# A change to a kernel

A Trainium2 kernel in Tile for eight cores. Each change is traced through the code before it is run; then its result is given, and at the end why.

## The inputs

From the reference program:

~~~python
kernel_name = 'mk_conv_preact_d2_conv_nchw256_c8e142'
~~~

The reference program's inputs, by name, type and shape, before any split over the cores:

~~~text
x: bfloat16 [8, 256, 96, 96]
L0_conv_w1: bfloat16 [256, 256]
L0_conv_b1: bfloat16 [256]
L0_conv_w2: bfloat16 [256, 256]
L0_conv_b2: bfloat16 [256]
L0_conv_w3: bfloat16 [256, 256]
L0_conv_b3: bfloat16 [256]
L0_conv_w_out: bfloat16 [256, 256]
L0_conv_temperature: bfloat16 [8, 1, 1]
L1_conv_Wq: bfloat16 [32, 256]
L1_conv_bq: bfloat16 [32]
L1_conv_Wk: bfloat16 [32, 256]
L1_conv_bk: bfloat16 [32]
L1_conv_Wv: bfloat16 [256, 256]
L1_conv_bv: bfloat16 [256]
~~~

## The kernel

This version passes the check below. Parts that the changes do not touch are left out, as marked.

~~~python
import math
import concourse.bass as bass
from concourse import mybir
from concourse.libnrt import PhysicalAddress, get_dma_mask_from_physical, logical_to_physical_core_id
from concourse.masks import make_block_diagonal, make_identity
AF = mybir.ActivationFunctionType
OP = mybir.AluOpType
AX = mybir.AxisListType
BF = mybir.dt.bfloat16
F32 = mybir.dt.float32
ET = mybir.EngineType
B, C, H, W = 8, 256, 96, 96
N = H * W
NC = 8
NS = N // NC
NT = NS // 128
CH = 384
NCH = NS // CH
QW = NS // 4
GN = 8 * N
RW = H // NC
BW = 1024 + 8
LAND = 3
PI = math.pi
GROUPS = [list(range(8))]
SYNC = mybir.DependencyInfo(mybir.DependencyClass.Sync, mybir.DependencyReason.DATA)
def input_shard_spec():
    return {}
def kernel(tc, ins, outs):
# ... lines 30 to 32 left out
    PE, ACT, DVE, POOL, SP = nc.tensor, nc.scalar, nc.vector, nc.gpsimd, nc.sync
    pid_s = nc.sync.partition_id()
    pid_a = nc.scalar.partition_id()
    pid_v = nc.vector.partition_id()
    def bc(ap, shape):
        return ap.to_broadcast(shape)
    const = tc.sbuf_pool(name="const", bufs=1)
    with const as cp:
        W1 = cp.tile([128, 2, 256], BF, name="W1")
        W2 = cp.tile([128, 2, 256], BF, name="W2")
        W3 = cp.tile([128, 2, 256], BF, name="W3")
        WO = cp.tile([128, 2, 256], BF, name="WO")
        WV = cp.tile([128, 2, 256], BF, name="WV")
        WQ = cp.tile([32, 256], BF, name="WQ")
        WK = cp.tile([32, 256], BF, name="WK")
        rows = cp.tile([1, 4 * 256 + 64 + 8], BF, name="rows")
        xs = cp.tile([128, B, 2, NS], BF, name="xs")
        xh = cp.tile([128, B, 8, 2, RW * RW], BF, name="xh")
        sxa = cp.tile([128, 8, B, 2, RW], BF, name="sxa")
        gath = cp.tile([128, 8, BW], BF, name="gath")
        psA = tc.psum_pool(name="psA", bufs=1)
        sbA = tc.sbuf_pool(name="sbA", bufs=1)
        with psA as pa, sbA as sa:
            X = sa.tile([128, 2, H, W], BF, name="X")
# ... lines 57 to 59 left out
            hi = [(84, 96), (72, 84), (60, 72), None]
            def ld(r, eng):
                src = xb if eng is SP else xb2
                for j in range(2):
                    eng.dma_start(out=X[:, j, r[0]:r[1], :], in_=src[:, j, r[0]:r[1], :])
# ... lines 65 to 90 left out
            ident = cp.tile([128, 128], BF, name="ident")
            make_identity(nc, ident[:])
            identf = cp.tile([128, 128], F32, name="identf")
            DVE.tensor_copy(identf[:], ident[:])
            ones = cp.tile([128, 128], BF, name="ones")
            DVE.memset(ones[:], 1.0)
            onesf = cp.tile([1, 1], F32, name="onesf")
            DVE.memset(onesf[:], 1.0)
            g8 = cp.tile([128, 128], F32, name="g8")
            make_block_diagonal(nc, g8[:], 8)
            bd32 = cp.tile([128, 128], F32, name="bd32")
            make_block_diagonal(nc, bd32[:], 32)
            negm = cp.tile([128, 128], F32, name="negm")
            DVE.tensor_scalar(negm[:], bd32[:], -1.0, 1e30, OP.add, OP.mult)
            def itile(pool_, shape, name, pattern, base, mul, mask=None):
                ti = sa.tile(shape, mybir.dt.int32, name=name + "i")
                POOL.iota(ti[:], pattern=pattern, base=base, channel_multiplier=mul)
                if mask:
                    DVE.tensor_scalar(ti[:], ti[:], mask, None, OP.bitwise_and)
                t = pool_.tile(shape, F32, name=name)
                DVE.tensor_copy(t[:], ti[:])
                return t
# ... lines 113 to 116 left out
            e0 = cp.tile([128, 128], F32, name="e0")
            DVE.tensor_scalar(e0[:], cyc[:], 0.0, 1.0 / 32, OP.is_equal, OP.mult)
            DVE.tensor_tensor(e0[:], e0[:], bd32[:], OP.mult)
            ang = sa.tile([128, 2, 128], F32, name="ang")
            pi_ = sa.tile([128, 128], mybir.dt.int32, name="pi_")
# ... lines 122 to 128 left out
            DVE.tensor_scalar(ang[:, 1], ang[:, 1], -1.0, 16.0, OP.mult, OP.add)
            ACT.activation(ang[:], ang[:], AF.Sin, scale=PI / 16)
            FC = cp.tile([128, 2, 128], BF, name="FC")
            DVE.scalar_tensor_tensor(FC[:], ang[:], 1.0 / 32, bc(bd32[:].rearrange("p (u d) -> p u d", u=1), [128, 2, 128]), OP.mult, OP.mult)
            sc_h = cp.tile([128, 2, H], F32, name="sc_h")
            scr = sa.tile([128, 2, H], F32, name="scr")
            DVE.tensor_copy(scr[:, 0], hcol[:])
            DVE.tensor_scalar(scr[:, 1], hcol[:], -1.0, 48.0, OP.mult, OP.add)
            ACT.activation(sc_h[:], scr[:], AF.Sin, scale=PI / 96)
            hown = sa.tile([128, RW], F32, name="hown")
            DVE.tensor_copy(hown[:], hcol[:, bass.ds(pid_v * RW, RW)])
            DVE.tensor_scalar(hown[:], hown[:], 1e-3, None, OP.max)
            pre = sa.tile([128, RW], F32, name="pre")
            ACT.activation(pre[:], hown[:], AF.Sin, scale=PI / 96)
            DVE.tensor_scalar(pre[:], pre[:], 1.0 / 96, None, OP.mult)
            CT = cp.tile([H, RW, H + 1], BF, name="CT")
            DVE.tensor_copy(CT[:, :, H], pre[:H])
            RH = RW // 2
            for g in range(2):
                gs_ = slice(g * RH, (g + 1) * RH)
                th = sa.tile([H, 2, RH, H], F32, name="th", tag="th", bufs=1)
                DVE.tensor_tensor(
# ... lines 151 to 158 left out
            def tp(shape, dt=F32):
                return pa.tile(shape, dt, tag="tp", bufs=4, name="tp")
            W12T = cp.tile([128, 2, 512], BF, name="W12T")
            WOT = cp.tile([128, 2, 256], BF, name="WOT")
            WVT = cp.tile([128, 2, 256], BF, name="WVT")
            WQKT = cp.tile([128, 2, 160], BF, name="WQKT")
            def wtrans(src, dst, o0):
                p = tp([128, 2, 256], BF)
                for k in range(2):
                    for m in range(2):
                        PE.transpose(p[:, k, m * 128:(m + 1) * 128], in_=src[:, m, k * 128:(k + 1) * 128], identity=ident[:])
                ACT.copy(dst[:, :, o0:o0 + 256], p[:])
            G = [pa.tile([128, 512], F32, name=f"G{i}", tag=f"G{i}") for i in range(4)]
            NEO = 4
            EOs = [sa.tile([128, 2, 2, 258], BF, name=f"EO{i}") for i in range(NEO)]
            for t in EOs:
                POOL.memset(t[:, :, :, 256:258], 1.0)
            state = {"first": True, "eo": 0, "cnt": 0}
            def gram(lt, rt, np_, last):
                st = state["first"]
                state["first"] = False
                PE.matmul(G[0][:, 0:257], lhsT=lt[:np_, 0, 0:128], rhs=rt[:np_, 0, 0:257], start=st, stop=last)
                PE.matmul(G[1][:, 0:129], lhsT=lt[:np_, 0, 128:256], rhs=rt[:np_, 0, 128:257], start=st, stop=last)
                PE.matmul(G[2][:, 0:256], lhsT=lt[:np_, 1, 0:128], rhs=rt[:np_, 1, 0:256], start=st, stop=last)
                PE.matmul(G[3][:, 0:128], lhsT=lt[:np_, 1, 128:256], rhs=rt[:np_, 1, 128:256], start=st, stop=last)
            def evac(dst, src):
                state["cnt"] += 1
                if state["cnt"] % 3 == 0:
                    DVE.tensor_copy(dst, src)
                else:
                    ACT.copy(dst, src)
            def tiles_of(e, o_, spans, half, last):
                for i in range(0, len(spans), 2):
# ... lines 192 to 197 left out
                    EO = EOs[state["eo"] % NEO]
# ... lines 199 to 214 left out
            for ck in range(len(r8)):
                h0, h1 = r8[ck]
                nh = h1 - h0
                e = sa.tile([128, 2, 6, W], BF, name="e", tag="e", bufs=2)
                o_ = sa.tile([128, 2, 6, W], BF, name="o", tag="o", bufs=2)
# ... lines 220 to 229 left out
            ez = sa.tile([128, 2, 2, W], BF, name="ez")
            oz = sa.tile([128, 2, 2, W], BF, name="oz")
# ... lines 232 to 236 left out
            sxs = sa.tile([128, B, 2, RW], BF, name="sxs")
            def shift(b):
                snd = sa.tile([128, 8, 2, RW, RW], BF, name="snd", tag="snd", bufs=2)
                for g in range(0, RW, 4):
# ... lines 241 to 244 left out
                    xT = sa.tile([H, 4, 256], BF, name="xT", tag="xT", bufs=2)
# ... lines 246 to 252 left out
                inc = ccx.remote_dma_broadcast_einops(
                    xh[:, b].rearrange("p r j f -> p r (j f)"), snd[:].rearrange("p s j m h -> p s (j m h)"),
                    remote_sem=ccx.sems[b], rearrange="R p S f -> S p R f")
                ccx.wait_inc(ccx.sems[b], inc, acquire=[xh[:, b]])
            with tc.collective(replica_groups=GROUPS, shared_outs=[xh[:], sxa[:]], sems=B + 1) as ccx:
                for b in range(B):
                    shift(b)
                inc = ccx.remote_dma_broadcast_einops(
                    sxa[:].rearrange("p r b j h -> p r (b j h)"), sxs[:].rearrange("p b j h -> p (b j h)"),
                    remote_sem=ccx.sems[B], repeat="R p f -> S p R f")
                ccx.wait_inc(ccx.sems[B], inc, acquire=[sxa[:]])
            cols_p = tp([128, 512])
            cols = cp.tile([128, 8], F32, name="cols")
            one1 = ones[0:1, 0:1]
            def col(dst, row_ap):
                PE.matmul(dst, lhsT=row_ap, rhs=one1, start=True, stop=True)
            rrow = cp.tile([1, 3, 4, 32], BF, name="rrow")
            for j in range(2):
# ... lines 271 to 280 left out
            PE.matmul(cols_p[:, 64:320], lhsT=ones[0:1, :], rhs=rows[0:1, off["L0_conv_b2"]:off["L0_conv_b2"] + 256], start=True, stop=True)
            DVE.tensor_copy(cols[:, 0:7], cols_p[:, 0:7])
            b3c = cp.tile([128, 2], BF, name="b3c")
            DVE.tensor_copy(b3c[:], cols_p[:, 2:4])
            bkb = cp.tile([128, 32], F32, name="bkb")
            DVE.tensor_copy(bkb[:], cols_p[:, 16:48])
            b2b = cp.tile([128, 256], F32, name="b2b")
            DVE.tensor_copy(b2b[:], cols_p[:, 64:320])
            st = sa.tile([128, 4], F32, name="st")
            junk = sa.tile([128, 128], F32, name="junk")
            dg = sa.tile([128, 4], F32, name="dg")
# ... lines 292 to 300 left out
            ur = sa.tile([1, 2, 256], F32, name="ur")
# ... lines 302 to 307 left out
            mom = sa.tile([128, 4], F32, name="mom")
            DVE.tensor_scalar(mom[:], gs[:, 0:4], 1.0 / GN, None, OP.mult)
            var = sa.tile([128, 2], F32, name="var")
# ... lines 311 to 314 left out
            s1 = sa.tile([128, 2], F32, name="s1")
            DVE.reciprocal(s1[:], var[:])
            dm = sa.tile([128, 2], F32, name="dm")
            DVE.scalar_tensor_tensor(dm[:], st[:, 0:2], 1.0 / N, mom[:, 0:2], OP.mult, OP.subtract)
            dmb = sa.tile([128, 2], BF, name="dmb")
            DVE.tensor_copy(dmb[:], dm[:])
            nm = sa.tile([128, 2, 2], BF, name="nm")
            DVE.tensor_scalar(nm[:, :, 0], mom[:, 0:2], -1.0, None, OP.mult)
            DVE.scalar_tensor_tensor(nm[:, :, 1], mom[:, 0:2], -1.0, nm[:, :, 0], OP.mult, OP.subtract)
            WsT = sa.tile([128, 2, 512], BF, name="WsT")
            for j in range(2):
                DVE.tensor_scalar(WsT[:, j], W12T[:, j], s1[:, j:j + 1], None, OP.mult)
            Qs = sa.tile([128, 384], F32, name="Qs")
            ACT.copy(Qs[:, 0:256], G[2][:, 0:256])
            ACT.copy(Qs[:, 256:384], G[3][:, 0:128])
            SR = sa.tile([128, 2, 2, 256], BF, name="SR")
# ... lines 331 to 337 left out
            prod = sa.tile([128, 2, 512], BF, name="prod")
# ... lines 339 to 347 left out
            T = sa.tile([128, 2, 256], BF, name="T")
# ... lines 349 to 355 left out
            be1 = sa.tile([128, 2], F32, name="be1")
            DVE.tensor_tensor(be1[:], bp[:, 0:2], cols[:, 0:2], OP.add)
            be2 = sa.tile([128, 256], F32, name="be2")
            DVE.tensor_tensor(be2[:], bp[:, 256:512], b2b[:], OP.add)
            nbe1 = sa.tile([128, 2], F32, name="nbe1")
# ... lines 361 to 367 left out
            nq = sa.tile([128, 2], F32, name="nq")
# ... lines 369 to 371 left out
            nk = sa.tile([128, 256], F32, name="nk")
# ... lines 373 to 384 left out
            L = sa.tile([128, 2, 128], F32, name="L")
            mx = sa.tile([128, 2], F32, name="mx")
            sm = sa.tile([128, 2], F32, name="sm")
            A = sa.tile([128, 2, 128], BF, name="A")
# ... lines 389 to 403 left out
            GT = sa.tile([128, 2, 2, 128], BF, name="GT")
# ... lines 405 to 409 left out
            mine = sa.tile([128, BW], BF, name="mine")
            mineM = mine[:, 0:1024].rearrange("p (k m) -> p k m", k=2)
            cf = sa.tile([128, 4], F32, name="cf")
# ... lines 413 to 427 left out
            with tc.collective(replica_groups=GROUPS, shared_outs=[gath[:]], sems=1) as cc:
                inc = cc.remote_dma_broadcast_einops(gath[:], mine[:], remote_sem=cc.sems[0], repeat="R p f -> S p R f")
                cc.wait_inc(cc.sems[0], inc, acquire=[gath[:]])
            wtrans(WO, WOT, 0)
            wtrans(WV, WVT, 0)
# ... lines 433 to 436 left out
            for k in range(2):
                ACT.copy(WQKT[:, k, 0:128].rearrange("p (u d) -> p u d", u=4), bc(p[:, k, 0:32].rearrange("p (u d) -> p u d", u=1), [128, 4, 32]))
            ACT.copy(WQKT[:, :, 128:160], p[:, :, 32:64])
        with tc.sbuf_pool(name="sbB", bufs=1) as sb, tc.psum_pool(name="psB", bufs=1) as pb:
            def big(shape):
                return pb.tile(shape, F32, tag="big", bufs=4, name="big")
            def sml(shape, dt=F32):
                return pb.tile(shape, dt, tag="sml", bufs=4, name="sml")
            def t_(name, shape, dt, bufs=2):
                return sb.tile(shape, dt, name=name, tag=name, bufs=bufs)
            cst = sb.tile([128, 8, 4], F32, name="cst")
            DVE.tensor_tensor(cst[:], gath[:, :, 1024:1028], gath[:, :, 1028:1032], OP.add)
            per = [dict() for _ in range(B)]
            stas = [sb.tile([128, 8, 4], F32, name=f"sta{i}") for i in range(4)]
            kxas = [sb.tile([128, 8, 128], BF, name=f"kxa{i}") for i in range(3)]
            stores = []
            lands = [sb.tile([128, 7, NS], BF, name=f"land{i}") for i in range(LAND)]
            def s1(b):
                d = per[b]
                gM = gath[:, b, 0:1024].rearrange("p (k m) -> p k m", k=2)
                gF = cst[:, b]
                x1 = d["x1"] = xs[:, b]
                x1T = d["x1T"] = t_("x1T", [128, NT, 256], BF, 2)
                acc = t_("acc", [128, 2, NCH], F32)
                stm = t_("stm", [128, 4], F32)
                tbp = sml([128, 4, H])
                for q in range(4):
                    for k in range(2):
                        PE.matmul(tbp[:, q], lhsT=gM[:, k, q * 128:(q + 1) * 128], rhs=sxa[:, :, b, k], start=k == 0, stop=k == 1)
                tab = t_("tab", [128, 4, H], BF)
                tmp = t_("tmp", [128, 4, H], F32, 1)
                for ct in range(2):
                    cr, ci = gF[:, 2 * ct:2 * ct + 1], gF[:, 2 * ct + 1:2 * ct + 2]
                    for q, ca, cb, op in ((2 * ct, cr, ci, OP.subtract), (2 * ct + 1, ci, cr, OP.add)):
                        DVE.scalar_tensor_tensor(tmp[:, q], sc_h[:, 0], ca, tbp[:, q], OP.mult, OP.add)
                        DVE.scalar_tensor_tensor(tab[:, q], sc_h[:, 1], cb, tmp[:, q], OP.mult, op)
                for ch in range(NCH):
                    sl = slice(ch * CH, (ch + 1) * CH)
                    z = t_("z", [128, 2, CH], BF, 2)
                    for ct in range(2):
                        sq2 = []
                        for q, m in ((2 * ct, 2 * ct + 1), (2 * ct + 1, 2 * ct)):
                            re = big([128, CH])
                            for k in range(2):
                                rhs = xh[:, b, :, k].rearrange("p r (m h) -> p m r h", h=RW)[:, ch * 4:ch * 4 + 4]
                                PE.matmul(re[:], lhsT=gM[:, k, m * 128:(m + 1) * 128], rhs=rhs, start=k == 0, stop=False)
                            PE.matmul(re[:], lhsT=ident[:], rhs=bc(tab[:, q:q + 1], [128, 4, H]), start=False, stop=True)
                            t = t_("t", [128, CH], BF, 4)
                            ACT.activation(t[:], re[:], AF.Square)
                            sq2.append(t)
                        m2 = big([128, CH])
                        PE.matmul(m2[:], lhsT=ident[:], rhs=sq2[0][:], start=True, stop=False)
                        PE.matmul(m2[:], lhsT=ident[:], rhs=sq2[1][:], start=False, stop=True)
                        ACT.activation(z[:, ct], m2[:], AF.Sqrt)
                    for ct in range(2):
                        cs = slice(ct * 128, (ct + 1) * 128)
                        y = big([128, CH])
                        for k in range(2):
                            PE.matmul(y[:], lhsT=WOT[:, k, cs], rhs=z[:, k], start=k == 0, stop=k == 1)
                        DVE.scalar_tensor_tensor(x1[:, ct, sl], y[:], 1.0, xs[:, b, ct, sl], OP.mult, OP.add, accum_out=acc[:, ct, ch:ch + 1])
                    p = sml([128, 3, 256], BF)
                    for q in range(3):
                        n0 = ch * CH + q * 128
                        for ct in range(2):
                            PE.transpose(p[:, q, ct * 128:(ct + 1) * 128], in_=x1[:, ct, n0:n0 + 128], identity=ident[:])
                    DVE.tensor_copy(x1T[:, ch * 3:ch * 3 + 3], p[:])
                sq = t_("sq", [128, NS], BF, 1)
                for ct in range(2):
                    ACT.activation(sq[:], x1[:, ct], AF.Square, accum_out=stm[:, 2 + ct:3 + ct])
                DVE.tensor_reduce(stm[:, 0:2], acc[:], AX.X, OP.add)
                sta = d["sta"] = stas[b % 4]
                inc = cc.remote_dma_broadcast_einops(sta[:], stm[:], remote_sem=cc.sems[b], repeat="R p f -> S p R f")
                cc.wait_inc(cc.sems[b], inc, acquire=[sta[:]])
            def s2(b):
                d = per[b]
# ... lines 512 to 521 left out
                ACT.activation(var[:], var[:], AF.Sqrt)
                sc = d["sc"] = t_("sc", [128, 2], F32, 3)
                DVE.reciprocal(sc[:], var[:])
# ... lines 525 to 529 left out
                Ws = t_("Ws", [128, 2, 160], BF)
# ... lines 531 to 533 left out
                for k in range(2):
                    for z in range(2):
                        PE.matmul(bp[:, 0:1], lhsT=Ws[:, k, 0:128], rhs=nm[:, k, z:z + 1], start=k == 0 and z == 0, stop=k == 1 and z == 1)
                for k in range(2):
                    for z in range(2):
                        PE.matmul(bp[:, 32:64], lhsT=bc(nm[:, k, z:z + 1], [128, 128]), rhs=Ws[:, k, 128:160], start=k == 0 and z == 0, stop=k == 1 and z == 1)
                bq = t_("bq", [128, 1], F32)
                DVE.tensor_tensor(bq[:], bp[:, 0:1], cols[:, 6:7], OP.add)
                bk = t_("bk", [128, 1, 32], F32)
                DVE.tensor_tensor(bk[:, 0], bp[:, 32:64], bkb[:], OP.add)
                qp = sml([128, QW])
                for j in range(4):
                    for k in range(2):
                        PE.matmul(qp[32 * j:32 * j + 32, :], lhsT=Ws[:, k, 0:32], rhs=x1[:, k, j * QW:(j + 1) * QW], start=k == 0, stop=k == 1)
                kp = sml([128, NT, 32])
                for n in range(NT):
                    for k in range(2):
                        PE.matmul(kp[:, n], lhsT=x1[:, k, n * 128:(n + 1) * 128], rhs=Ws[:, k, 128:160], start=k == 0, stop=k == 1)
                h = t_("h", [128, 2, QW], F32)
                DVE.tensor_scalar(h[:, 0], qp[:], bq[:, 0:1], None, OP.add)
                DVE.tensor_tensor(h[:, 1].rearrange("p (n d) -> p n d", d=32), kp[:], bc(bk[:], [128, NT, 32]), OP.add)
                ab = t_("ab", [128, 2, QW], F32, 1)
                ACT.activation(ab[:], h[:], AF.Abs)
                ACT.activation(ab[:], ab[:], AF.Exp, scale=-1.0)
                ACT.activation(ab[:], ab[:], AF.Ln, bias=1.0)
                qk = d["qk"] = t_("qk", [128, 2, QW], BF, 3)
                DVE.scalar_tensor_tensor(qk[:], h[:], 0.0, ab[:], OP.max, OP.add)
                kT = qk[:, 1].rearrange("p (n d) -> p n d", d=32)
# ... lines 562 to 576 left out
                if 2 * b + 1 >= LAND:
                    first = next(i for i in nc.cur_bb.bb.instructions[n0:] if i.engine == ET.Pool)
                    for s in stores[2 * b + 1 - LAND]:
                        tc.add_manual_dep(first, s.name, SYNC, reason="slot is free")
                cc.wait_inc(cc.sems[B + b], inc, acquire=[kxa[:]])
            def s3(b):
                d = per[b]
                x1, sc, qk, kxa = d["x1"], d["sc"], d["qk"], d["kxa"]
                kr = sml([128, 128])
                for r in range(8):
                    PE.matmul(kr[:], lhsT=ident[:], rhs=kxa[:, r], start=r == 0, stop=r == 7)
                kg = t_("kg", [128, 2, 4, 32], BF)
                for ct in range(2):
                    src = kr[:, ct * 32:(ct + 1) * 32].rearrange("p (u d) -> p u d", u=1)
                    DVE.tensor_scalar(kg[:, ct], bc(src, [128, 4, 32]), sc[:, ct:ct + 1], None, OP.mult)
                ksl = t_("ksl", [128, 32], F32)
                DVE.tensor_copy(ksl[:], kr[:, 96:128])
                kse = t_("kse", [1, 4, 32], F32)
                for j in range(4):
                    DVE.tensor_tensor(kse[:, j], ksl[0:1], kr[0:1, 64:96], OP.add)
                ksb = t_("ksb", [1, 4, 32], BF)
                DVE.tensor_copy(ksb[:], kse[:])
                ap_ = sml([128, 256])
                for k in range(2):
                    PE.matmul(ap_[:], lhsT=kg[:, k].rearrange("p a b -> p (a b)"), rhs=WVT[:, k], start=k == 0, stop=False)
                PE.matmul(ap_[:], lhsT=ksb[:].rearrange("p a b -> p (a b)"), rhs=rows[0:1, off["L1_conv_bv"]:off["L1_conv_bv"] + 256], start=False, stop=True)
                at4 = t_("at4", [128, 256], BF)
                ACT.copy(at4[:], ap_[:])
                kc = sml([128, 1])
                PE.matmul(kc[:], lhsT=kse[:].rearrange("p a b -> p (a b)"), rhs=onesf[:], start=True, stop=True)
                kcs = t_("kcs", [128, 1], F32)
                DVE.tensor_scalar(kcs[:], kc[:], 1e-6, None, OP.add)
                bdk = t_("bdk", [128, 128], BF)
                DVE.tensor_scalar(bdk[:], bd32[:], kcs[:, 0:1], None, OP.mult)
                dn = sml([128, QW])
                PE.matmul(dn[:], lhsT=bdk[:], rhs=qk[:, 0], start=True, stop=True)
                rd = t_("rd", [128, QW], F32)
                DVE.reciprocal(rd[:], dn[:])
                qn = t_("qn", [128, QW], BF)
                DVE.tensor_tensor(qn[:], qk[:, 0], rd[:], OP.mult)
                for ct in range(2):
                    for j in range(4):
                        js = slice(j * QW, (j + 1) * QW)
                        f = big([128, QW])
                        PE.matmul(f[:], lhsT=at4[32 * j:32 * j + 32, ct * 128:(ct + 1) * 128], rhs=qn[32 * j:32 * j + 32, :], start=True, stop=True)
                        DVE.tensor_tensor(x1[:, ct, js], f[:], x1[:, ct, js], OP.add)
                    i = 2 * b + ct
                    land = lands[i % LAND]
                    ob = out[b].rearrange("(j c) h w -> c j (h w)", j=2)[:, ct]
                    sem = cc.sems[2 * B + i]
                    for arm in tc.SwitchCoreId([ET.Pool], n=256):
                        me = arm.logical % 8
                        if me == 0:
                            cc.wait_inc(sem, 3 * 16 + 4 * 8, acquire=[land[:]])
                            continue
                        root = logical_to_physical_core_id(arm.logical - me, arm.node_id_4)
                        to = PhysicalAddress.from_phys(root % 128)
                        cc.remote_dma(
                            land[:, me - 1], x1[:, ct], remote_sem=sem, pid=to.pnc, routing_id=to.rid,
                            dma_engine_mask=get_dma_mask_from_physical(arm.pa.phys, root),
                        )
                    stores.append([
                        SP.dma_start(out=ob[:, 0:NS], in_=x1[:, ct], cond=(pid_s == 0)).ins,
                        SP.dma_start(out=ob[:, NS:N].rearrange("c (r n) -> c r n", r=7), in_=land[:], cond=(pid_s == 0)).ins,
                    ])
            shared = [t[:] for t in (*stas, *kxas, *lands)]
            with tc.collective(replica_groups=GROUPS, shared_outs=shared, sems=4 * B) as cc:
                for step in range(B + 2):
                    if step < B:
                        s1(step)
                    if 0 <= step - 2 < B:
                        s3(step - 2)
                    if 0 <= step - 1 < B:
                        s2(step - 1)
~~~

## The check

Each version is built for the chip and then run in the instruction-level simulator with its race detector on. The run must end, and the outputs must be finite and agree with the reference within bounds. A version can fail by a data race, a semaphore race, a deadlock, NaN or inf, wrong values, a read of memory that it has not written, or a refusal by the build. The simulator fills memory that was never written with NaN and refuses most reads of bytes that still belong to an earlier tile. Tile gives a tile its slot at its first write; tiles of one tag take their slots in the order in which the code first writes them, while other ready work may be reordered; a deadlock over slots is found when the kernel is built.

## Change 1, to the kernel above

~~~diff
--- before.py
+++ after.py
@@ -38,13 +38,8 @@
         return ap.to_broadcast(shape)
     const = tc.sbuf_pool(name="const", bufs=1)
     with const as cp:
-        W1 = cp.tile([128, 2, 256], BF, name="W1")
-        W2 = cp.tile([128, 2, 256], BF, name="W2")
-        W3 = cp.tile([128, 2, 256], BF, name="W3")
         WO = cp.tile([128, 2, 256], BF, name="WO")
         WV = cp.tile([128, 2, 256], BF, name="WV")
-        WQ = cp.tile([32, 256], BF, name="WQ")
-        WK = cp.tile([32, 256], BF, name="WK")
         rows = cp.tile([1, 4 * 256 + 64 + 8], BF, name="rows")
         xs = cp.tile([128, B, 2, NS], BF, name="xs")
         xh = cp.tile([128, B, 8, 2, RW * RW], BF, name="xh")
@@ -53,6 +48,11 @@
         psA = tc.psum_pool(name="psA", bufs=1)
         sbA = tc.sbuf_pool(name="sbA", bufs=1)
         with psA as pa, sbA as sa:
+            W1 = sa.tile([128, 2, 256], BF, name="W1")
+            W2 = sa.tile([128, 2, 256], BF, name="W2")
+            W3 = sa.tile([128, 2, 256], BF, name="W3")
+            WQ = sa.tile([32, 256], BF, name="WQ")
+            WK = sa.tile([32, 256], BF, name="WK")
             X = sa.tile([128, 2, H, W], BF, name="X")
             xb = x[bass.ds(pid_s, 1)].rearrange("b (j c) h w -> c (b j) h w", j=2)
             xb2 = x[bass.ds(pid_a, 1)].rearrange("b (j c) h w -> c (b j) h w", j=2)
@@ -90,7 +90,9 @@
                 )
             ident = cp.tile([128, 128], BF, name="ident")
             make_identity(nc, ident[:])
-            identf = cp.tile([128, 128], F32, name="identf")
+            nident = cp.tile([128, 128], BF, name="nident")
+            DVE.tensor_scalar(nident[:], ident[:], -1.0, None, OP.mult)
+            identf = sa.tile([128, 128], F32, name="identf")
             DVE.tensor_copy(identf[:], ident[:])
             ones = cp.tile([128, 128], BF, name="ones")
             DVE.memset(ones[:], 1.0)
@@ -114,7 +116,7 @@
             prt = itile(sa, [128, 1], "prt", [[1, 1]], 0, 1, 31)
             hcol = itile(sa, [128, H], "hcol", [[1, H]], 0, 0)
             dif = itile(sa, [H, H], "dif", [[96, H]], 0, -96)
-            e0 = cp.tile([128, 128], F32, name="e0")
+            e0 = sa.tile([128, 128], F32, name="e0")
             DVE.tensor_scalar(e0[:], cyc[:], 0.0, 1.0 / 32, OP.is_equal, OP.mult)
             DVE.tensor_tensor(e0[:], e0[:], bd32[:], OP.mult)
             ang = sa.tile([128, 2, 128], F32, name="ang")
@@ -128,25 +130,37 @@
             DVE.tensor_scalar(ang[:, 0], ang[:, 0], -1.0, 8.0, OP.mult, OP.add)
             DVE.tensor_scalar(ang[:, 1], ang[:, 1], -1.0, 16.0, OP.mult, OP.add)
             ACT.activation(ang[:], ang[:], AF.Sin, scale=PI / 16)
-            FC = cp.tile([128, 2, 128], BF, name="FC")
+            FC = sa.tile([128, 2, 128], BF, name="FC")
             DVE.scalar_tensor_tensor(FC[:], ang[:], 1.0 / 32, bc(bd32[:].rearrange("p (u d) -> p u d", u=1), [128, 2, 128]), OP.mult, OP.mult)
-            sc_h = cp.tile([128, 2, H], F32, name="sc_h")
+            sc_h = sa.tile([128, 2, H], F32, name="sc_h")
             scr = sa.tile([128, 2, H], F32, name="scr")
             DVE.tensor_copy(scr[:, 0], hcol[:])
             DVE.tensor_scalar(scr[:, 1], hcol[:], -1.0, 48.0, OP.mult, OP.add)
             ACT.activation(sc_h[:], scr[:], AF.Sin, scale=PI / 96)
+            SEL = cp.tile([8, 4, H], BF, name="SEL")
+            r4i = sa.tile([8, 1], mybir.dt.int32, name="r4i")
+            POOL.iota(r4i[:], pattern=[[1, 1]], base=0, channel_multiplier=1)
+            DVE.tensor_scalar(r4i[:], r4i[:], 3, None, OP.bitwise_and)
+            r4f = sa.tile([8, 5], F32, name="r4f")
+            DVE.tensor_copy(r4f[:, 4:5], r4i[:])
+            for q in range(4):
+                DVE.tensor_scalar(r4f[:, q:q + 1], r4f[:, 4:5], float(q), None, OP.is_equal)
+            selt = sa.tile([8, H], F32, name="selt")
+            for q in range(4):
+                DVE.tensor_scalar(selt[:], sc_h[0:8, 1], r4f[:, q ^ 1:(q ^ 1) + 1], 1.0 if q % 2 else -1.0, OP.mult, OP.mult)
+                DVE.scalar_tensor_tensor(SEL[:, q], sc_h[0:8, 0], r4f[:, q:q + 1], selt[:], OP.mult, OP.add)
             hown = sa.tile([128, RW], F32, name="hown")
             DVE.tensor_copy(hown[:], hcol[:, bass.ds(pid_v * RW, RW)])
             DVE.tensor_scalar(hown[:], hown[:], 1e-3, None, OP.max)
             pre = sa.tile([128, RW], F32, name="pre")
             ACT.activation(pre[:], hown[:], AF.Sin, scale=PI / 96)
             DVE.tensor_scalar(pre[:], pre[:], 1.0 / 96, None, OP.mult)
-            CT = cp.tile([H, RW, H + 1], BF, name="CT")
+            CT = sa.tile([H, RW, H + 1], BF, name="CT")
             DVE.tensor_copy(CT[:, :, H], pre[:H])
             RH = RW // 2
             for g in range(2):
                 gs_ = slice(g * RH, (g + 1) * RH)
-                th = sa.tile([H, 2, RH, H], F32, name="th", tag="th", bufs=1)
+                th = sa.tile([H, 2, RH, H], F32, name="th", tag="snd", bufs=2)
                 DVE.tensor_tensor(
                     th[:, 0], bc(dif[:].rearrange("p (u m) -> p u m", u=1), [H, RH, H]),
                     bc(hown[:H, gs_].rearrange("p (h u) -> p h u", u=1), [H, RH, H]), OP.add)
@@ -158,10 +172,10 @@
                 DVE.tensor_tensor(CT[:, gs_, 0:H], th[:, 0], bc(pre[:H, gs_].rearrange("p (h u) -> p h u", u=1), [H, RH, H]), OP.mult)
             def tp(shape, dt=F32):
                 return pa.tile(shape, dt, tag="tp", bufs=4, name="tp")
-            W12T = cp.tile([128, 2, 512], BF, name="W12T")
+            W12T = sa.tile([128, 2, 512], BF, name="W12T")
             WOT = cp.tile([128, 2, 256], BF, name="WOT")
             WVT = cp.tile([128, 2, 256], BF, name="WVT")
-            WQKT = cp.tile([128, 2, 160], BF, name="WQKT")
+            WQKT = cp.tile([128, 2, 128], BF, name="WQKT")
             def wtrans(src, dst, o0):
                 p = tp([128, 2, 256], BF)
                 for k in range(2):
@@ -266,7 +280,7 @@
             one1 = ones[0:1, 0:1]
             def col(dst, row_ap):
                 PE.matmul(dst, lhsT=row_ap, rhs=one1, start=True, stop=True)
-            rrow = cp.tile([1, 3, 4, 32], BF, name="rrow")
+            rrow = sa.tile([1, 3, 4, 32], BF, name="rrow")
             for j in range(2):
                 trow = rows[0:1, off["t"] + 4 * j:off["t"] + 4 * j + 4]
                 DVE.tensor_copy(rrow[:, j], bc(trow.rearrange("o (h u) -> o h u", u=1), [1, 4, 32]))
@@ -280,11 +294,11 @@
             PE.matmul(cols_p[:, 16:48], lhsT=ones[0:1, :], rhs=rows[0:1, off["L1_conv_bk"]:off["L1_conv_bk"] + 32], start=True, stop=True)
             PE.matmul(cols_p[:, 64:320], lhsT=ones[0:1, :], rhs=rows[0:1, off["L0_conv_b2"]:off["L0_conv_b2"] + 256], start=True, stop=True)
             DVE.tensor_copy(cols[:, 0:7], cols_p[:, 0:7])
-            b3c = cp.tile([128, 2], BF, name="b3c")
+            b3c = sa.tile([128, 2], BF, name="b3c")
             DVE.tensor_copy(b3c[:], cols_p[:, 2:4])
             bkb = cp.tile([128, 32], F32, name="bkb")
             DVE.tensor_copy(bkb[:], cols_p[:, 16:48])
-            b2b = cp.tile([128, 256], F32, name="b2b")
+            b2b = sa.tile([128, 256], F32, name="b2b")
             DVE.tensor_copy(b2b[:], cols_p[:, 64:320])
             st = sa.tile([128, 4], F32, name="st")
             junk = sa.tile([128, 128], F32, name="junk")
@@ -435,17 +449,17 @@
                 PE.transpose(p[:, k, 0:32], in_=WQ[:, k * 128:(k + 1) * 128], identity=ident[0:32, 0:32])
                 PE.transpose(p[:, k, 32:64], in_=WK[:, k * 128:(k + 1) * 128], identity=ident[0:32, 0:32])
             for k in range(2):
-                ACT.copy(WQKT[:, k, 0:128].rearrange("p (u d) -> p u d", u=4), bc(p[:, k, 0:32].rearrange("p (u d) -> p u d", u=1), [128, 4, 32]))
-            ACT.copy(WQKT[:, :, 128:160], p[:, :, 32:64])
+                ACT.copy(WQKT[:, k, 0:96].rearrange("p (u d) -> p u d", u=3), bc(p[:, k, 0:32].rearrange("p (u d) -> p u d", u=1), [128, 3, 32]))
+            ACT.copy(WQKT[:, :, 96:128], p[:, :, 32:64])
         with tc.sbuf_pool(name="sbB", bufs=1) as sb, tc.psum_pool(name="psB", bufs=1) as pb:
-            def big(shape):
-                return pb.tile(shape, F32, tag="big", bufs=4, name="big")
+            def big():
+                return pb.tile([128, NCH, 512], F32, tag="big", bufs=2, name="big")
             def sml(shape, dt=F32):
-                return pb.tile(shape, dt, tag="sml", bufs=4, name="sml")
+                return pb.tile(shape, dt, tag="sml", bufs=2, name="sml")
             def t_(name, shape, dt, bufs=2):
                 return sb.tile(shape, dt, name=name, tag=name, bufs=bufs)
-            cst = sb.tile([128, 8, 4], F32, name="cst")
-            DVE.tensor_tensor(cst[:], gath[:, :, 1024:1028], gath[:, :, 1028:1032], OP.add)
+            def c3(ap):
+                return ap.rearrange("p (a n) -> p a n", a=NCH)
             per = [dict() for _ in range(B)]
             stas = [sb.tile([128, 8, 4], F32, name=f"sta{i}") for i in range(4)]
             kxas = [sb.tile([128, 8, 128], BF, name=f"kxa{i}") for i in range(3)]
@@ -454,59 +468,63 @@
             def s1(b):
                 d = per[b]
                 gM = gath[:, b, 0:1024].rearrange("p (k m) -> p k m", k=2)
-                gF = cst[:, b]
                 x1 = d["x1"] = xs[:, b]
                 x1T = d["x1T"] = t_("x1T", [128, NT, 256], BF, 2)
-                acc = t_("acc", [128, 2, NCH], F32)
                 stm = t_("stm", [128, 4], F32)
+                cTp = sml([8, 128], BF)
+                PE.transpose(cTp[:], in_=gath[:, b, 1024:1032], identity=ident[:])
+                cT = t_("cT", [8, 128], BF)
+                DVE.tensor_copy(cT[:], cTp[:])
                 tbp = sml([128, 4, H])
                 for q in range(4):
                     for k in range(2):
-                        PE.matmul(tbp[:, q], lhsT=gM[:, k, q * 128:(q + 1) * 128], rhs=sxa[:, :, b, k], start=k == 0, stop=k == 1)
+                        PE.matmul(tbp[:, q], lhsT=gM[:, k, q * 128:(q + 1) * 128], rhs=sxa[:, :, b, k], start=k == 0, stop=False)
+                    PE.matmul(tbp[:, q], lhsT=cT[:], rhs=SEL[:, q], start=False, stop=True)
                 tab = t_("tab", [128, 4, H], BF)
-                tmp = t_("tmp", [128, 4, H], F32, 1)
+                DVE.tensor_copy(tab[:], tbp[:])
+                yield
+                z = t_("z", [128, 2, NS], BF, 2)
                 for ct in range(2):
-                    cr, ci = gF[:, 2 * ct:2 * ct + 1], gF[:, 2 * ct + 1:2 * ct + 2]
-                    for q, ca, cb, op in ((2 * ct, cr, ci, OP.subtract), (2 * ct + 1, ci, cr, OP.add)):
-                        DVE.scalar_tensor_tensor(tmp[:, q], sc_h[:, 0], ca, tbp[:, q], OP.mult, OP.add)
-                        DVE.scalar_tensor_tensor(tab[:, q], sc_h[:, 1], cb, tmp[:, q], OP.mult, op)
-                for ch in range(NCH):
-                    sl = slice(ch * CH, (ch + 1) * CH)
-                    z = t_("z", [128, 2, CH], BF, 2)
-                    for ct in range(2):
-                        sq2 = []
-                        for q, m in ((2 * ct, 2 * ct + 1), (2 * ct + 1, 2 * ct)):
-                            re = big([128, CH])
+                    t = t_("t", [128, 2, NS], BF, 2)
+                    for ri in range(2):
+                        q, m = 2 * ct + ri, 2 * ct + 1 - ri
+                        re = big()
+                        for ch in range(NCH):
                             for k in range(2):
                                 rhs = xh[:, b, :, k].rearrange("p r (m h) -> p m r h", h=RW)[:, ch * 4:ch * 4 + 4]
-                                PE.matmul(re[:], lhsT=gM[:, k, m * 128:(m + 1) * 128], rhs=rhs, start=k == 0, stop=False)
-                            PE.matmul(re[:], lhsT=ident[:], rhs=bc(tab[:, q:q + 1], [128, 4, H]), start=False, stop=True)
-                            t = t_("t", [128, CH], BF, 4)
-                            ACT.activation(t[:], re[:], AF.Square)
-                            sq2.append(t)
-                        m2 = big([128, CH])
-                        PE.matmul(m2[:], lhsT=ident[:], rhs=sq2[0][:], start=True, stop=False)
-                        PE.matmul(m2[:], lhsT=ident[:], rhs=sq2[1][:], start=False, stop=True)
-                        ACT.activation(z[:, ct], m2[:], AF.Sqrt)
-                    for ct in range(2):
-                        cs = slice(ct * 128, (ct + 1) * 128)
-                        y = big([128, CH])
+                                PE.matmul(re[:, ch, 0:CH], lhsT=gM[:, k, m * 128:(m + 1) * 128], rhs=rhs, start=k == 0, stop=False)
+                        for ch in range(NCH):
+                            PE.matmul(re[:, ch, 0:CH], lhsT=(ident if ri else nident)[:], rhs=bc(tab[:, q:q + 1], [128, 4, H]), start=False, stop=True)
+                        ACT.activation(c3(t[:, ri]), re[:, :, 0:CH], AF.Square)
+                        if ri:
+                            DVE.tensor_tensor(t[:, 0], t[:, 0], t[:, 1], OP.add)
+                            sq2 = t
+                        elif ct:
+                            ACT.activation(z[:, 0], sq2[:, 0], AF.Sqrt)
+                        yield
+                ACT.activation(z[:, 1], sq2[:, 0], AF.Sqrt)
+                yield
+                for ct in range(2):
+                    cs = slice(ct * 128, (ct + 1) * 128)
+                    y = big()
+                    for ch in range(NCH):
                         for k in range(2):
-                            PE.matmul(y[:], lhsT=WOT[:, k, cs], rhs=z[:, k], start=k == 0, stop=k == 1)
-                        DVE.scalar_tensor_tensor(x1[:, ct, sl], y[:], 1.0, xs[:, b, ct, sl], OP.mult, OP.add, accum_out=acc[:, ct, ch:ch + 1])
-                    p = sml([128, 3, 256], BF)
-                    for q in range(3):
-                        n0 = ch * CH + q * 128
-                        for ct in range(2):
-                            PE.transpose(p[:, q, ct * 128:(ct + 1) * 128], in_=x1[:, ct, n0:n0 + 128], identity=ident[:])
-                    DVE.tensor_copy(x1T[:, ch * 3:ch * 3 + 3], p[:])
-                sq = t_("sq", [128, NS], BF, 1)
-                for ct in range(2):
+                            PE.matmul(y[:, ch, 0:CH], lhsT=WOT[:, k, cs], rhs=z[:, k, ch * CH:(ch + 1) * CH], start=k == 0, stop=k == 1)
+                    DVE.scalar_tensor_tensor(c3(x1[:, ct]), y[:, :, 0:CH], 1.0, c3(x1[:, ct]), OP.mult, OP.add, accum_out=stm[:, ct:ct + 1])
+                    sq = t_("sq", [128, NS], BF, 1)
                     ACT.activation(sq[:], x1[:, ct], AF.Square, accum_out=stm[:, 2 + ct:3 + ct])
-                DVE.tensor_reduce(stm[:, 0:2], acc[:], AX.X, OP.add)
+                    yield
                 sta = d["sta"] = stas[b % 4]
                 inc = cc.remote_dma_broadcast_einops(sta[:], stm[:], remote_sem=cc.sems[b], repeat="R p f -> S p R f")
                 cc.wait_inc(cc.sems[b], inc, acquire=[sta[:]])
+                for g in range(NCH):
+                    p = sml([128, 3, 256], BF)
+                    for q in range(3):
+                        n0 = g * CH + q * 128
+                        for ct in range(2):
+                            PE.transpose(p[:, q, ct * 128:(ct + 1) * 128], in_=x1[:, ct, n0:n0 + 128], identity=ident[:])
+                    DVE.tensor_copy(x1T[:, g * 3:g * 3 + 3], p[:])
+                yield
             def s2(b):
                 d = per[b]
                 x1, x1T, sta = d["x1"], d["x1T"], d["sta"]
@@ -519,46 +537,45 @@
                 DVE.tensor_tensor(var[:], mom[:, 0:2], mom[:, 0:2], OP.mult)
                 DVE.tensor_tensor(var[:], mom[:, 2:4], var[:], OP.subtract)
                 DVE.tensor_scalar(var[:], var[:], 0.0, 1e-5, OP.max, OP.add)
-                ACT.activation(var[:], var[:], AF.Sqrt)
                 sc = d["sc"] = t_("sc", [128, 2], F32, 3)
-                DVE.reciprocal(sc[:], var[:])
+                POOL.tensor_tensor(sc[:], var[:], mhalf[:], OP.pow)
                 nmf = t_("nmf", [128, 2], F32)
                 DVE.tensor_scalar(nmf[:], mom[:, 0:2], -1.0, None, OP.mult)
                 nm = t_("nm", [128, 2, 2], BF)
                 DVE.tensor_copy(nm[:, :, 0], nmf[:])
                 DVE.tensor_tensor(nm[:, :, 1], nmf[:], nm[:, :, 0], OP.subtract)
-                Ws = t_("Ws", [128, 2, 160], BF)
+                yield
+                Ws = t_("Ws", [128, 2, 128], BF)
                 for k in range(2):
                     DVE.tensor_scalar(Ws[:, k], WQKT[:, k], sc[:, k:k + 1], None, OP.mult)
                 bp = sml([128, 64])
                 for k in range(2):
                     for z in range(2):
-                        PE.matmul(bp[:, 0:1], lhsT=Ws[:, k, 0:128], rhs=nm[:, k, z:z + 1], start=k == 0 and z == 0, stop=k == 1 and z == 1)
+                        PE.matmul(bp[0:96, 0:1], lhsT=Ws[:, k, 0:96], rhs=nm[:, k, z:z + 1], start=k == 0 and z == 0, stop=k == 1 and z == 1)
                 for k in range(2):
                     for z in range(2):
-                        PE.matmul(bp[:, 32:64], lhsT=bc(nm[:, k, z:z + 1], [128, 128]), rhs=Ws[:, k, 128:160], start=k == 0 and z == 0, stop=k == 1 and z == 1)
-                bq = t_("bq", [128, 1], F32)
-                DVE.tensor_tensor(bq[:], bp[:, 0:1], cols[:, 6:7], OP.add)
+                        PE.matmul(bp[:, 32:64], lhsT=bc(nm[:, k, z:z + 1], [128, 128]), rhs=Ws[:, k, 96:128], start=k == 0 and z == 0, stop=k == 1 and z == 1)
+                bq = t_("bq", [96, 1], F32)
+                DVE.tensor_tensor(bq[:], bp[0:96, 0:1], cols[0:96, 6:7], OP.add)
                 bk = t_("bk", [128, 1, 32], F32)
                 DVE.tensor_tensor(bk[:, 0], bp[:, 32:64], bkb[:], OP.add)
-                qp = sml([128, QW])
-                for j in range(4):
-                    for k in range(2):
-                        PE.matmul(qp[32 * j:32 * j + 32, :], lhsT=Ws[:, k, 0:32], rhs=x1[:, k, j * QW:(j + 1) * QW], start=k == 0, stop=k == 1)
+                yield
                 kp = sml([128, NT, 32])
                 for n in range(NT):
                     for k in range(2):
-                        PE.matmul(kp[:, n], lhsT=x1[:, k, n * 128:(n + 1) * 128], rhs=Ws[:, k, 128:160], start=k == 0, stop=k == 1)
-                h = t_("h", [128, 2, QW], F32)
-                DVE.tensor_scalar(h[:, 0], qp[:], bq[:, 0:1], None, OP.add)
-                DVE.tensor_tensor(h[:, 1].rearrange("p (n d) -> p n d", d=32), kp[:], bc(bk[:], [128, NT, 32]), OP.add)
-                ab = t_("ab", [128, 2, QW], F32, 1)
-                ACT.activation(ab[:], h[:], AF.Abs)
-                ACT.activation(ab[:], ab[:], AF.Exp, scale=-1.0)
-                ACT.activation(ab[:], ab[:], AF.Ln, bias=1.0)
-                qk = d["qk"] = t_("qk", [128, 2, QW], BF, 3)
-                DVE.scalar_tensor_tensor(qk[:], h[:], 0.0, ab[:], OP.max, OP.add)
-                kT = qk[:, 1].rearrange("p (n d) -> p n d", d=32)
+                        PE.matmul(kp[:, n], lhsT=x1[:, k, n * 128:(n + 1) * 128], rhs=Ws[:, k, 96:128], start=k == 0, stop=k == 1)
+                h = t_("h", [128, NT, 32], F32)
+                DVE.tensor_tensor(h[:], kp[:], bc(bk[:], [128, NT, 32]), OP.add)
+                qp = sml([96, CH])
+                for j in range(NCH):
+                    for k in range(2):
+                        PE.matmul(qp[32 * j:32 * j + 32, :], lhsT=Ws[:, k, 0:32], rhs=x1[:, k, j * CH:(j + 1) * CH], start=k == 0, stop=k == 1)
+                yield
+                kT = t_("kT", [128, NT, 32], BF)
+                ACT.activation(kT[:], h[:], AF.Softplus)
+                q_ = d["q"] = t_("q", [96, CH], BF, 3)
+                ACT.activation(q_[:], qp[:], AF.Softplus, bias=bq[:, 0:1])
+                yield
                 kx = sml([128, 3, 32])
                 for g in range(3):
                     for n in range(NT):
@@ -579,47 +596,60 @@
                     for s in stores[2 * b + 1 - LAND]:
                         tc.add_manual_dep(first, s.name, SYNC, reason="slot is free")
                 cc.wait_inc(cc.sems[B + b], inc, acquire=[kxa[:]])
+                yield
             def s3(b):
                 d = per[b]
-                x1, sc, qk, kxa = d["x1"], d["sc"], d["qk"], d["kxa"]
+                x1, sc, q_, kxa = d["x1"], d["sc"], d["q"], d["kxa"]
                 kr = sml([128, 128])
                 for r in range(8):
                     PE.matmul(kr[:], lhsT=ident[:], rhs=kxa[:, r], start=r == 0, stop=r == 7)
-                kg = t_("kg", [128, 2, 4, 32], BF)
+                kg = t_("kg", [128, 2, 3, 32], BF)
                 for ct in range(2):
                     src = kr[:, ct * 32:(ct + 1) * 32].rearrange("p (u d) -> p u d", u=1)
-                    DVE.tensor_scalar(kg[:, ct], bc(src, [128, 4, 32]), sc[:, ct:ct + 1], None, OP.mult)
-                ksl = t_("ksl", [128, 32], F32)
-                DVE.tensor_copy(ksl[:], kr[:, 96:128])
-                kse = t_("kse", [1, 4, 32], F32)
-                for j in range(4):
-                    DVE.tensor_tensor(kse[:, j], ksl[0:1], kr[0:1, 64:96], OP.add)
-                ksb = t_("ksb", [1, 4, 32], BF)
+                    DVE.tensor_scalar(kg[:, ct], bc(src, [128, 3, 32]), sc[:, ct:ct + 1], None, OP.mult)
+                ksl = t_("ksl", [1, 1, 32], F32)
+                DVE.tensor_copy(ksl[:, 0], kr[0:1, 96:128])
+                kse = t_("kse", [1, 3, 32], F32)
+                DVE.tensor_tensor(kse[:], bc(ksl[:], [1, 3, 32]), bc(kr[0:1, 64:96].rearrange("p (u d) -> p u d", u=1), [1, 3, 32]), OP.add)
+                ksb = t_("ksb", [1, 3, 32], BF)
                 DVE.tensor_copy(ksb[:], kse[:])
-                ap_ = sml([128, 256])
+                yield
+                kc = sml([96, 1])
+                PE.matmul(kc[:], lhsT=kse[:].rearrange("p a b -> p (a b)"), rhs=onesf[:], start=True, stop=True)
+                kcs = t_("kcs", [96, 1], F32)
+                DVE.tensor_scalar(kcs[:], kc[:], 1e-6, None, OP.add)
+                kcb = t_("kcb", [96, 2], BF)
+                DVE.tensor_copy(kcb[:, 0:1], kcs[:])
+                DVE.tensor_tensor(kcb[:, 1:2], kcs[:], kcb[:, 0:1], OP.subtract)
+                ap_ = sml([96, 256])
                 for k in range(2):
                     PE.matmul(ap_[:], lhsT=kg[:, k].rearrange("p a b -> p (a b)"), rhs=WVT[:, k], start=k == 0, stop=False)
                 PE.matmul(ap_[:], lhsT=ksb[:].rearrange("p a b -> p (a b)"), rhs=rows[0:1, off["L1_conv_bv"]:off["L1_conv_bv"] + 256], start=False, stop=True)
-                at4 = t_("at4", [128, 256], BF)
+                at4 = t_("at4", [96, 256], BF)
                 ACT.copy(at4[:], ap_[:])
-                kc = sml([128, 1])
-                PE.matmul(kc[:], lhsT=kse[:].rearrange("p a b -> p (a b)"), rhs=onesf[:], start=True, stop=True)
-                kcs = t_("kcs", [128, 1], F32)
-                DVE.tensor_scalar(kcs[:], kc[:], 1e-6, None, OP.add)
-                bdk = t_("bdk", [128, 128], BF)
-                DVE.tensor_scalar(bdk[:], bd32[:], kcs[:, 0:1], None, OP.mult)
-                dn = sml([128, QW])
-                PE.matmul(dn[:], lhsT=bdk[:], rhs=qk[:, 0], start=True, stop=True)
-                rd = t_("rd", [128, QW], F32)
-                DVE.reciprocal(rd[:], dn[:])
-                qn = t_("qn", [128, QW], BF)
-                DVE.tensor_tensor(qn[:], qk[:, 0], rd[:], OP.mult)
+                yield
+                dn = sml([128, NT, 2])
+                for n in range(NT):
+                    j, o_ = n // 3, (n % 3) * 128
+                    PE.matmul(dn[:, n], lhsT=q_[32 * j:32 * j + 32, o_:o_ + 128], rhs=kcb[32 * j:32 * j + 32, :], start=True, stop=True)
+                rd = t_("rd", [128, NT], F32)
+                DVE.tensor_reduce(rd[:], dn[:], AX.X, OP.add)
+                DVE.reciprocal(rd[:], rd[:])
+                rb = t_("rb", [128, NT], BF)
+                DVE.tensor_copy(rb[:], rd[:])
+                yield
+                rp = sml([96, CH])
+                for n in range(NT):
+                    j, o_ = n // 3, (n % 3) * 128
+                    PE.matmul(rp[32 * j:32 * j + 32, o_:o_ + 128], lhsT=bc(rb[:, n:n + 1], [128, 32]), rhs=ident[:], start=True, stop=True)
+                qn = t_("qn", [96, CH], BF)
+                DVE.tensor_tensor(qn[:], q_[:], rp[:], OP.mult)
+                yield
                 for ct in range(2):
-                    for j in range(4):
-                        js = slice(j * QW, (j + 1) * QW)
-                        f = big([128, QW])
-                        PE.matmul(f[:], lhsT=at4[32 * j:32 * j + 32, ct * 128:(ct + 1) * 128], rhs=qn[32 * j:32 * j + 32, :], start=True, stop=True)
-                        DVE.tensor_tensor(x1[:, ct, js], f[:], x1[:, ct, js], OP.add)
+                    f = big()
+                    for j in range(NCH):
+                        PE.matmul(f[:, j, 0:CH], lhsT=at4[32 * j:32 * j + 32, ct * 128:(ct + 1) * 128], rhs=qn[32 * j:32 * j + 32, :], start=True, stop=True)
+                    DVE.tensor_tensor(c3(x1[:, ct]), f[:, :, 0:CH], c3(x1[:, ct]), OP.add)
                     i = 2 * b + ct
                     land = lands[i % LAND]
                     ob = out[b].rearrange("(j c) h w -> c j (h w)", j=2)[:, ct]
@@ -639,12 +669,20 @@
                         SP.dma_start(out=ob[:, 0:NS], in_=x1[:, ct], cond=(pid_s == 0)).ins,
                         SP.dma_start(out=ob[:, NS:N].rearrange("c (r n) -> c r n", r=7), in_=land[:], cond=(pid_s == 0)).ins,
                     ])
+                    yield
+            mhalf = sb.tile([128, 2], F32, name="mhalf")
+            DVE.memset(mhalf[:], -0.5)
             shared = [t[:] for t in (*stas, *kxas, *lands)]
-            with tc.collective(replica_groups=GROUPS, shared_outs=shared, sems=4 * B) as cc:
+            with tc.collective(replica_groups=GROUPS, shared_outs=shared, sems=4 * B) as cc, tc.manual_schedule(engines={ET.PE, ET.Activation, ET.DVE}):
+                ORDER = "131213123123132131231"
                 for step in range(B + 2):
-                    if step < B:
-                        s1(step)
-                    if 0 <= step - 2 < B:
-                        s3(step - 2)
-                    if 0 <= step - 1 < B:
-                        s2(step - 1)
+                    g = {
+                        "1": s1(step) if step < B else iter(()),
+                        "2": s2(step - 1) if 0 <= step - 1 < B else iter(()),
+                        "3": s3(step - 2) if 0 <= step - 2 < B else iter(()),
+                    }
+                    for c in ORDER:
+                        next(g[c], None)
+                    for c in "321":
+                        for _ in g[c]:
+                            pass
~~~

### Trace

1. The hunks in order.
 - W1, W2, W3, WQ, WK move from `cp` to `sa`. So do `identf`, `e0`, `FC`, `sc_h`, `CT`, `W12T`, `rrow`, `b3c` and `b2b`.
 - `nident`, `SEL`, `r4i`, `r4f` and `selt` are new. `th` joins tag `snd`. `WQKT` becomes [128,2,128].
 - `big` becomes [128,3,512] with 2 slots, and `sml` drops to 2 slots. `cst` goes.
 - `s1` becomes a generator: coefficients go through `cTp`/`cT`/`SEL`, `re` and `y` cover three chunks, and sums land directly in `stm`.
 - `s2` yields, uses `POOL.tensor_tensor(..., OP.pow)` and `Softplus`, and splits `qk` into `kT` and `q_` of 96 partitions.
 - `s3` works on 96 partitions, with new `kcb`, `rb` and `rp`, a reshaped `dn` and a three-bank `f`.
 - The driver interleaves by `ORDER` under `tc.manual_schedule` for PE, ACT and DVE.

2. Moved tiles: does anything printed read them after `sa` closes? The old `s1` read `sc_h` and `cst`; the new one reads `SEL` and `gath[:, b, 1024:1032]`. `WQ` and `WK` are last read in the transposes before `sbB` opens. `nident`, `SEL`, `WOT`, `WVT`, `WQKT`, `bkb`, `cols` and `bd32` stay in `cp`. No printed late read remains.

3. Tag `snd`: `th` is 2·6·96·4 = 4608 bytes and `snd` is 8·2·12·12·2 = 4608 bytes. Both `th` tiles are written before the first `snd`, and as the two sizes are equal the slots do not grow. In the second phase `z` and `t` grow by about 6 KiB each, while `const` loses over 11 KiB and `ab`, `tmp`, `h` and `rd` shrink. Space is not the issue.

4. PSUM in `pb`: `big` is 3·512·4 = 6144 bytes, three banks, times 2 slots = 6; `sml` adds 2. Eight banks fill exactly. `psA` has closed by then.

5. Signs in `SEL`. For q=0 the old table was sc1·ci − (sc0·cr + tbp). The new one is tbp + sc0·cr − sc1·ci, applied through `nident`, which gives the same value. For q=1 it is tbp + sc0·ci + sc1·cr through `ident`, as before. Rows 4 to 7 carry the second half of the coefficients, and `bitwise_and` with 3 maps them to rows 0 to 3. For q=2 and q=3 the selected rows are 2 and 3. The algebra holds; `SEL` in bf16 costs rounding comparable to `tab`, which already was bf16.

6. Accumulation in `re`: three groups are open at once, one per `re[:, ch, 0:CH]`. Each `ch` starts on its own 2 KiB bank, so a `start` clears only its own bits. In `tbp` the four groups share a bank but run one after another, so a later clear harms no open sum.

7. Slots against `ORDER`. The digit 1 occurs at 0,2,4,6,9,12,15,17,20, nine pieces. The digit 2 occurs at 3,7,10,14,18, five pieces. The digit 3 occurs at 1,5,8,11,13,16,19; six pieces and an empty call. Which `sml` tile lives across a yield? Only `qp`, written at 10 and read by `Softplus` at 14. Position 11 writes `rp`: `kp` was already read by the `h` add at 10, so one slot is free. Position 12 needs no `sml` and 13 needs only `big`. At 20 three `p` tiles each die at their own copy. Every `big` tile is consumed within its piece. A slot cycle does not form in the printed lines.

8. `stores[2 * b + 1 - LAND]` with LAND=3 is index 2b−2. It is appended by `s3(b-1)`, ct 0, at position 13, before `s2(b)`'s last piece at 18. For b=1 that is `stores[0]`, present. For b=7 it is index 12, appended by `s3(6)`. `n0` is set in left-out lines. The index exists on each trip.

9. Reuse of `stas` and `kxas`. `sta(b)` goes out at position 20 of step b, after `s3(b-2)` has consumed `kxa(b-2)` from every core, which puts every core past its read of `sta(b-4)`. `kxa(b)` needs `sta(b)` from all, sent after each core's DVE read `kr` of b−3 in step b−1. The interleaving tightens these chains.

10. Operands: `pow` takes `var` and `mhalf`, both SBUF, as GpSimd requires. `kse` and `qn` each have one PSUM input. `cTp` is bf16 like its source, as a transpose needs. `Softplus` replaces max(h,0)+ln(1+exp(−|h|)), the same function; the Trainium skill does not list its table explicitly. `bq` has 96 rows, matching `qp`. `mhalf` is written before the generators run.

11. `qp` and `rp`: `qp[32 * j:32 * j + 32, :]` is a column tile with K=128. `rp` likewise has K=128 from `rb`, with outputs in quadrants 0, 1 and 2. Different column tiles may share a bank on disjoint partitions. Each `rp` product is a single start/stop matmul, so bit clearing costs nothing.

12. `dn`: `PE.matmul(dn[:, n], lhsT=q_[32 * j:32 * j + 32, o_:o_ + 128], rhs=kcb[32 * j:32 * j + 32, :], ...)` with `j = n // 3`. Trips n=0..2 use partitions 0..31, row tile 0; n=3..5 use 32..63, row tile 32; n=6..8 use 64..95. The output always has 128 partitions, so all four quadrants. `dn = sml([128, NT, 2])` is 9·2·4 = 72 bytes, one bank. Is anything between n=2 and n=3 that orders the two writes?

13. There is no other instruction in that loop, and both are PE instructions, for which Tile leaves only queue order. The Trainium skill (PSUM page) states that different row tiles cannot access one PSUM bank at the same time, that software must synchronise them, and that two such writes of one tiling mode into one bank × quadrant collide, with silently wrong sums at one or two columns. Each output here is two columns. The TensorE page says that matmuls in distinct row groups run concurrently, a few ns apart; in-order completion does not keep their writes apart. Disjoint columns do not help, since collision goes by bank × quadrant.

14. Does the passing code already do this in the printed lines? Its `dn` was one K=128 matmul. Its `f` used row tiles 32j but with a fresh `big` tile per j, hence separate banks. The new `f[:, j, 0:CH]` also separates j by bank: j=0,1,2 go to banks 0,1,2. Only `dn` joins three row tiles in one bank. The single-row-tile matmul after K=128 ones in `ap_` and `tbp` is a different case, since a K=128 matmul occupies every row group.

15. Weighing: slots, semaphores, signs and space close. The unguarded fault is at n=2→3 and n=5→6 in `s3`, first met at step 2 position 8, before any output of b=0 is stored. It is a conflict of PE writes in one PSUM bank, which belongs with data races. It depends on overlap being counted by the check, so some chance of a pass remains. The forecast is a PSUM bank conflict.

Verdict before the run: it fails with a data race (chance of passing: 40 in 100).

### Result

The version failed with a data race.

~~~text
concourse.bass_interp.WorkerRaceCondition: Worker process crashed during simulation: 1 (exit code 1), 2 (exit code 1), 3 (exit code 1), 4 (exit code 1), 5 (exit code 1), 6 (exit code 1), 7 (exit code 1), 8 (exit code 1)
Worker 1 raised bass_rust.PsumBankConflict: PSUM bank conflict (core 0): PE WRITE(sml_2055) and the earlier PE WRITE(sml_2055) both use PSUM bank 1, partitions 0-31, and nothing orders them: the earlier instruction is PE instruction #2152 and engine PE is only synchronized with PE instructions through #2112. PSUM collision: two Tensor Engine matmuls from different row tiles (stationary operands at SBUF partitions 0 and 32, tiling mode 32x128) write the same PSUM bank quadrant (partitions 0-127 and 0-127) without ordering. The PE array runs different row tiles of one tiling mode concurrently; o [cut]
Prior Instruction I-2058 :  PE Matmult out=[dt.float32@sml_2055_set+4:[[18, 128], [1, 2]]] in=[dt.bfloat16@kcb_2017_set:[[2, 32], [1, 2]], dt.bfloat16@q_1848_set+256:[[384, 32], [1, 128]]] start_tensor_calc=True stop_tensor_calc=True tile_size=(32, 128) tile_position=(0, 0) ldweights=False  layer=timed_kernel
Current Instruction I-2059 :  PE Matmult out=[dt.float32@sml_2055_set+6:[[18, 128], [1, 2]]] in=[dt.bfloat16@kcb_2017_set+64:[[2, 32], [1, 2]], dt.bfloat16@q_1848_set+12288:[[384, 32], [1, 128]]] start_tensor_calc=True stop_tensor_calc=True tile_size=(32, 128) tile_position=(32, 0) ldweights=False  layer=timed_kernel
Prior Instruction Traceback:
File "kernel.py", line 685, in kernel
next(g[c], None)
File "kernel.py", line 634, in s3
PE.matmul(dn[:, n], lhsT=q_[32 * j:32 * j + 32, o_:o_ + 128], rhs=kcb[32 * j:32 * j + 32, :], start=True, stop=True)
~~~

## Trying a fix

Steps 12 and 13 found this. I-2058 (n=2) and I-2059 (n=3) write sml_2055, bank 1, from row tiles (0, 0) and (32, 0). A bank for each j supplies the separation, as `f` does; `qp` and `rp` contract over 128 partitions and need none.

~~~diff
--- before.py
+++ after.py
@@ -629,10 +629,11 @@
                 ACT.copy(at4[:], ap_[:])
                 yield
-                dn = sml([128, NT, 2])
+                dn = big()
                 for n in range(NT):
                     j, o_ = n // 3, (n % 3) * 128
-                    PE.matmul(dn[:, n], lhsT=q_[32 * j:32 * j + 32, o_:o_ + 128], rhs=kcb[32 * j:32 * j + 32, :], start=True, stop=True)
+                    c0 = 2 * (n % 3)
+                    PE.matmul(dn[:, j, c0:c0 + 2], lhsT=q_[32 * j:32 * j + 32, o_:o_ + 128], rhs=kcb[32 * j:32 * j + 32, :], start=True, stop=True)
                 rd = t_("rd", [128, NT], F32)
-                DVE.tensor_reduce(rd[:], dn[:], AX.X, OP.add)
+                DVE.tensor_reduce(c3(rd[:]), dn[:, :, 0:6].rearrange("p a (m t) -> p a m t", t=2), AX.X, OP.add)
                 DVE.reciprocal(rd[:], rd[:])
                 rb = t_("rb", [128, NT], BF)
~~~

Each row tile now has its own bank, and n = 3j + m keeps the order of `rd`. PSUM stays at 6 + 2 banks: the tile uses an existing `big` slot and is consumed by the reduction before the yield, so no slot cycle forms. The reduction reads only the six written columns per bank. New risks are its four-dimensional operand and faults hidden in the later pieces of `s3`, which the failed run had not reached. A pass is likelier than not. Chance of passing: 77 in 100.

The patched version passed the check.

The pass confirms that one bank for each `j` closes the reported conflict, and that the four-dimensional reduction builds and gives right values; the patched version was not run on a chip. It cures the fault: `dn` keeps its nine split matmuls, and no two row tiles meet in one of its banks. It gives up the single-bank `dn`, which now occupies one of the two three-bank `big` slots. No other printed place needs mending.

## Why change 1 failed

The deciding rule is on the Trainium skill's PSUM page: two matmuls from different row tiles of one tiling mode may not write one bank and quadrant without ordering between them, and disjoint columns do not help. Before the change, `dn` was a single K=128 matmul on `bdk`, so it had no row tiles to keep apart.

A chip's results would be at risk too: the PSUM page measured silently wrong sums at one or two columns, and each write here has two (this kernel on a chip: not run).

The trace in hindsight. The forecast was right. Step 12 decided it, by running n=0..8 by hand and seeing `j` change the stationary operand's partitions while the output stayed in one 72-byte, one-bank tile; step 13 supplied the rule. Recounts agree: nine, five and six pieces in `ORDER`, 4608 bytes for `th` and for `snd`, eight PSUM banks, store index 2b−2. The result settles step 15's doubt: the check does count this overlap. Step 9 leaned on left-out lines for the `sta` reads and the `kxa` slot choice, and step 8 on those that set `n0`. The patched version passed, so the check found no second fault behind the first.

To carry over. When one matmul is split into several whose stationary operands start at partitions 0, 32 and 64, check whether their outputs share a PSUM bank and quadrant: queue order on PE does not separate different row tiles of one tiling mode, even at disjoint columns.
